# Pre-LN multi-head retention layer followed by a routed mixture-of-experts layer

A Trainium2 kernel in raw Bass, and a series of changes to it. Each change is traced through the code, then its result is given.

Two sequences of 1024 tokens are processed in eight blocks of 128, with a chunkwise retention state carried from block to block. Each compute engine runs its own `step(n, ...)`: the scalar engine normalises and copies, the tensor engine projects, scores and transposes, the vector engine takes statistics, rotations and routing, and the Pool engine takes powers, gates and key weights. Four ring banks `bankA` to `bankD` and four banks `bankU[b][par]` of PSUM are reused many times within a step. Every hand-over is a semaphore count written by hand, such as `x_nb`, `rot_add` or `ids_add`. After the last block a slot table sends gathered rows of `payload` through the experts, and the results are scattered to `out`.

## The inputs

The reference program's inputs, by name, type and shape:

~~~text
L0_attn_x: float32 [2, 1024, 128]
L0_attn_Wq: float32 [512, 128]
L0_attn_Wk: float32 [512, 128]
L0_attn_Wv: float32 [1024, 128]
L0_attn_Wg: float32 [1024, 128]
L0_attn_Wo: float32 [128, 1024]
L0_attn_gn_weight: float32 [1024]
L0_attn_gn_bias: float32 [1024]
L0_ffn_centroids: float32 [8, 128]
L0_ffn_ln_g: float32 [8, 128]
L0_ffn_ln_b: float32 [8, 128]
L0_ffn_W1: float32 [8, 128, 512]
L0_ffn_b1: float32 [8, 512]
L0_ffn_W2: float32 [8, 512, 128]
L0_ffn_b2: float32 [8, 128]
~~~

## The kernel

This version passes the check below. Parts that the changes do not touch are left out, as marked.

~~~python
from contextlib import ExitStack
import numpy as np
import concourse.bass as bass
from concourse import mybir
F32 = mybir.dt.float32
F32R = mybir.dt.float32r
I32 = mybir.dt.int32
U32 = mybir.dt.uint32
ALU = mybir.AluOpType
ACT = mybir.ActivationFunctionType
AX = mybir.AxisListType
ds = bass.ds
P = 128
B, T, HID = 2, 1024, 128
H, D, V = 8, 64, 128
NC = T // P
HP = H // 2
E, F = 8, 512
FC = F // P
EPS = 1e-5
NTOK = B * T
NT = NTOK // P
SLOTS = NT + E - 1
SLOTW = 24
QT = NT
RING = 4
PAD_ROW = 4096
_at = 0
def _col(n):
    global _at
    _at += n
    return slice(_at - n, _at)
C_ID = _col(P)
C_COS = _col(NC * D)
C_SIN = _col(NC * D)
C_GV = _col(H)
C_EPS = _col(H)
C_GCV = _col(HP * V)
C_MASK = _col(H * P)
C_PART = _col(1)
C_TRI = _col(P)
C_IOTA = _col(P)
C_SLOT = _col(SLOTW)
C_FIRST = _col(E)
C_STEP = _col(NT)
C_TOK = _col(NT)
C_ONES = _col(P)
C_ALL = _at
# ... lines 49 to 76 left out
def preln_retention_moe_kernel(nc, x_in, wqkvg_in, wo_in, gn_in, cen_in, lng_in, lnb_in,
                               w1_in, b1_in, w2_in, b2_in, const_in, out):
    ctx = ExitStack()
    with ctx:
        def sb(name, shape, dt=F32):
            return ctx.enter_context(nc.sbuf_tensor(name, shape, dt))
        def sem(name):
            return ctx.enter_context(nc.semaphore(name))
        payload = nc.dram_tensor("payload", (NTOK, 2 * HID), F32, kind="Internal").ap()
# ... lines 86 to 129 left out
        bankA, bankB, bankC, bankD = [ctx.enter_context(nc.psum_tensor(f"bank{c}", [P, 512], F32)) for c in "ABCD"]
        ring = [bankA, bankB, bankC, bankD]
        bankU = [[ctx.enter_context(nc.psum_tensor(f"bankU{b}{par}", [P, 512], F32)) for par in range(2)] for b in range(B)]
# ... lines 133 to 148 left out
        zero_u = sb("zero_u", [P, 2], U32)
        expert_i = sb("expert_i", [1, SLOTW], I32)
        sgf = sg[:, :, :, :].rearrange("p a h n -> p (a h n)")
        erow = sgf[:, 0:1024].rearrange("p (r n) -> p r n", r=RING)
        eout = sgf[:, 1024:1536].rearrange("p (r n) -> p r n", r=RING)
        resid = sgf[:, 1536:2048].rearrange("p (r n) -> p r n", r=RING)
        exT = sgf[:, 2048:2048 + 2 * P].rearrange("p (a t) -> p a t", a=2)
        hidT = sgf[:, 2560:3584].rearrange("p (a c t) -> p a c t", a=2, c=FC)
        w1_cur = sb("w1_cur", [P, 2, F])
        w2_cur = sb("w2_cur", [P, RING, F])
        b1_cur = sb("b1_cur", [P, RING, FC])
        ident = cst[:, C_ID]
        cos_t = cst[:, C_COS].rearrange("p (n d) -> p n d", d=D)
        sin_t = cst[:, C_SIN].rearrange("p (n d) -> p n d", d=D)
        mask_t = cst[:, C_MASK].rearrange("p (a n) -> p a n", a=2)
        x_in_sem = [sem(f"x_in_sem{i}") for i in range(2)]
        id_in = sem("id_in")
        c_in = [sem(f"c_in{i}") for i in range(2)]
        w_in = [sem(f"w_in{i}") for i in range(3)]
        small_in = sem("small_in")
        wo_in_sem = sem("wo_in_sem")
        w1_in_sem = sem("w1_in_sem")
        w2_in_sem = sem("w2_in_sem")
        b_in = [sem("b1_in_sem"), sem("b2_in_sem")]
        w_hi_done, w_lo_done = sem("w_hi_done"), sem("w_lo_done")
        x_var, x_rstd, x_nb = sem("x_var"), sem("x_rstd"), sem("x_nb")
        xn_done = sem("xn_done")
        xT_mm, xT_hi_done, xT_lo_done = sem("xT_mm"), sem("xT_hi_done"), sem("xT_lo_done")
        g_mm, sg_done = sem("g_mm"), sem("sg_done")
        qk_mm, rot_mul, rot_add = sem("qk_mm"), sem("rot_mul"), sem("rot_add")
        v_mm, v_done = sem("v_mm"), sem("v_done")
        qkT_mm, qkT_done = sem("qkT_mm"), sem("qkT_done")
        sc_mm, sc_done = sem("sc_mm"), sem("sc_done")
        u_mm, u_var, u_rstd, z_done = sem("u_mm"), sem("u_var"), sem("u_rstd"), sem("z_done")
        kg_done, decayed, st_mm, st_done = sem("kg_done"), sem("decayed"), sem("st_mm"), sem("st_done")
# ... lines 184 to 188 left out
        dve = sem("dve_chain")
        pool_init, pool_chain = sem("pool_init"), sem("pool_chain")
        chosen_done, rank_mm, rank_read, one_done, ids_mm, ids_add = (
            sem(n) for n in ("chosen_done", "rank_mm", "rank_read", "one_done", "ids_mm", "ids_add"))
        plan_done, table_done = sem("plan_done"), sem("table_done")
        row_placed = sem("row_placed")
        e_in = [sem(f"e_in{i}") for i in range(RING)]
        e_out = [sem(f"e_out{i}") for i in range(RING)]
        slots_mm = sem("slots_mm")
        ezT_mm, exT_done, w1_done, w2_done, h_mm, hid_done = (
            sem(n) for n in ("ezT_mm", "exT_done", "w1_done", "w2_done", "h_mm", "hid_done"))
        y_mm, eo_done, resid_done = (sem(n) for n in ("y_mm", "eo_done", "resid_done"))
        block = ctx.enter_context(nc.Block())
        @block.sync
        def _(sp):
            x_rows = x_in.rearrange("b (n p) d -> p b n d", p=P)
            for b in range(B):
                sp.dma_start(x_all[:, b, 0:2, :], x_rows[:, b, 0:2, :]).then_inc(x_in_sem[0], 16)
            sp.dma_start(cst[:, C_ID], const_in[:, C_ID]).then_inc(id_in, 16)
            for i in range(3):
                sp.dma_start(w_raw[:, 1024 * i:1024 * i + 1024], wqkvg_in[:, 1024 * i:1024 * i + 1024]).then_inc(w_in[i], 16)
            sp.dma_start(cst[:, P:C_GCV.start], const_in[:, P:C_GCV.start]).then_inc(c_in[0], 16)
            for b in range(B):
                sp.dma_start(x_all[:, b, 2:NC, :], x_rows[:, b, 2:NC, :]).then_inc(x_in_sem[1], 16)
            sp.dma_start(cst[:, C_GCV.start:C_ALL], const_in[:, C_GCV.start:C_ALL]).then_inc(c_in[1], 16)
            sp.dma_start(gn[:, :, :], gn_in).then_inc(small_in, 16)
            sp.dma_start(cen[:, :], cen_in).then_inc(small_in, 16)
            sp.dma_start(lng[:, :], lng_in).then_inc(small_in, 16)
            sp.dma_start(lnb[:, :], lnb_in).then_inc(small_in, 16)
            sp.dma_start(wo[:, :, :], wo_in).then_inc(wo_in_sem, 16)
            sp.dma_start(w1[:, :], w1_in).then_inc(w1_in_sem, 16)
            sp.dma_start(w2[:, :, :, :], w2_in).then_inc(w2_in_sem, 16)
            sp.dma_start(b1[:, :], b1_in).then_inc(b_in[0], 16)
            sp.dma_start(b2_rep[:, :], b2_in.partition_broadcast(P)).then_inc(b_in[1], 16)
            def store_rows(n):
                sp.wait_ge(rn_done, n)
                sp.wait_ge(rs_done, n)
                sp.dma_start(payload.rearrange("(b n p) c -> p b n c", b=B, p=P)[:, :, ds(n - 1, 1), :]
                             .rearrange("p b a c -> p b (a c)"), rows[:, :, :]).then_inc(pay_out, 16)
            with sp.Fori(1, NC + 1) as n:
                store_rows(n)
        @block.gpsimd
        def _(pool):
            chain = {"base": 0, "n": 0}
            def link(ins):
                chain["n"] += 1
                ins.then_inc(pool_chain, 1)
                pool.wait_ge(pool_chain, chain["base"] + chain["n"])
            pool.memset(half_row[:, :], -0.5).then_inc(pool_init, 1)
            pool.memset(zero_u[:, :], 0).then_inc(pool_init, 1)
            pool.wait_ge(pool_init, 2)
            def rstd(out_ap, in_ap):
                return pool.tensor_tensor(out_ap, in_ap, half_row[:, 0:in_ap.shape[1]], ALU.pow)
            def rstd_heads(n, b):
                pool.wait_ge(u_var, 2 * n + b + 1)
                link(rstd(rs_u[:, b, :], ve_u[:, b, :]))
                pool.tensor_tensor(nb_u[:, b, :], mean_u[:, b, :], rs_u[:, b, :], ALU.mult).then_inc(u_rstd, 1)
            def decay_state(n, b):
                pool.wait_ge(u_mm, 2 * n + b + 1)
                pool.tensor_tensor(state[:, b, :], state[:, b, :], cst[:, C_GCV], ALU.mult).then_inc(decayed, 1)
            def rotate(n, i):
                pool.wait_ge(rot_mul, 4 * n + i + 1)
                pool.tensor_tensor(rot[:, i, :], rot[:, i, :], rot_sin[:, i % 2, :], ALU.add).then_inc(rot_add, 1)
            def gate(n, j):
                pool.wait_ge(za_done, 4 * n + j + 1)
                y = yT[:, 2 * j:2 * j + 2, :].rearrange("p h n -> p (h n)")
                pool.tensor_tensor(y, y, sg[:, ds(n % 2, 1), 2 * j:2 * j + 2, :].rearrange("p a h n -> p (a h n)"),
                                   ALU.mult).then_inc(y_done, 1)
            def weigh_keys(n, b):
                pool.wait_ge(rot_add, 4 * n + 2 * b + 2)
                pool.tensor_tensor(kg[:, b, :].rearrange("p (h d) -> p h d", h=H),
                                   rot[:, 2 * b + 1, :].rearrange("p (h d) -> p h d", h=H),
                                   cst[:, C_GV].unsqueeze(2).broadcast_to([P, H, D]), ALU.mult).then_inc(kg_done, 1)
            def step(n, prev2, prev, cur, next1, next2):
                if prev:
                    gate(n - 1, 0)
                    gate(n - 1, 1)
                if next1:
                    for i in range(4):
                        rotate(n + 1, i)
                if prev:
                    gate(n - 1, 2)
                    gate(n - 1, 3)
                if cur:
                    rstd_heads(n, 0)
                    if prev and next1:
                        decay_state(n, 0)
                        decay_state(n, 1)
                    rstd_heads(n, 1)
                if prev:
                    pool.wait_ge(z_var, n)
                    rstd(rs_z, tmp_z[2]).then_inc(z_rstd, 1)
                    pool.wait_ge(z_rstd, 2 * n - 1)
                    link(pool.tensor_tensor(pool_z, rs_z, rs_z, ALU.mult))
                    link(pool.tensor_tensor(pool_z, pool_z, var_z, ALU.mult))
                    link(pool.tensor_tensor(pool_z, pool_z, eps_x[:, 0:B], ALU.add))
                    rstd(rs2_z, pool_z).then_inc(z_rstd, 1)
                    if prev2:
                        pool.wait_ge(pay_out, 16 * n - 16)
                    pool.wait_ge(z2_done, n)
                    pool.tensor_tensor(rows[:, :, 0:HID], x2[:, :, :], z2[:, :, :], ALU.add).then_inc(rs_done, 1)
                if next2:
                    for b in range(B):
                        pool.wait_ge(st_mm, 2 * n + b + 1)
                        weigh_keys(n + 1, b)
            for i, c in enumerate((slice(0, 2 * B), slice(2 * B, NT))):
                pool.wait_ge(x_var, i + 1)
                link(rstd(rs_x[:, c], ve_x[:, c]))
                pool.tensor_tensor(nb_x[:, c], mean_x[:, c], rs_x[:, c], ALU.mult).then_inc(x_nb, 1)
            for i in range(4):
                rotate(0, i)
            for b in range(B):
                weigh_keys(0, b)
            step(0, False, False, True, True, True)
            step(1, False, True, True, True, True)
            links = 3 + 2
            base = chain["n"]
            with pool.Fori(2, NC - 2) as n:
                chain.update(base=(n - 2) * links + base, n=0)
                step(n, True, True, True, True, True)
                assert chain["n"] == links, chain["n"]
            chain.update(base=(NC - 4) * links + base, n=0)
            step(NC - 2, True, True, True, True, False)
            step(NC - 1, True, True, True, False, False)
            step(NC, True, True, False, False, False)
            last_token = pool.to_reg(NTOK - 1)
            def place(k, j, which):
                pool.tensor_tensor(at[:, j + RING * which, which:which + 1], table[:, which, ds(k, 1)], zero_u[:, 0:1],
                                   ALU.add).then_inc(row_placed, 1)
            def gather(j):
                pool.indirect_dma_start(out=erow[:, j, :], out_offset=None, in_=payload,
                                        in_offset=bass.IndirectOffsetOnAxis(ap=at[:, j, 0:1], axis=0),
                                        bounds_check=last_token, oob_is_err=False).then_inc(e_in[j], 16)
            def scatter(j):
                pool.indirect_dma_start(out=out.rearrange("b t d -> (b t) d"), in_=eout[:, j, :], in_offset=None,
                                        out_offset=bass.IndirectOffsetOnAxis(ap=at[:, j + RING, 1:2], axis=0),
                                        bounds_check=last_token, oob_is_err=False).then_inc(e_out[j], 16)
            def tile(k, j, turn, has_prev, has_gather, has_place):
# ... lines 327 to 333 left out
                if not (isinstance(turn, int) and turn == 0):
                    pool.wait_ge(e_out[j], 16 * turn)
                pool.wait_ge(row_placed, 2 * k + 5 if has_place else k + SLOTS)
                place(k, j, 1)
                if has_gather:
# ... lines 339 to 356 left out
                tile(k, k % RING, k // RING, True, k + 4 < SLOTS, k + 5 < SLOTS)
            pool.wait_ge(row_placed, 2 * SLOTS)
            pool.wait_ge(eo_done, SLOTS)
            scatter((SLOTS - 1) % RING)
            for j in range(RING):
                pool.wait_ge(e_out[j], 16 * len(range(j, SLOTS, RING)))
        @block.scalar
        def _(act):
            def normalise_x(n):
                if isinstance(n, int) and n == 0:
                    act.wait_ge(x_nb, 1)
                else:
                    act.wait_ge(xT_mm, n)
                for b in range(B):
                    a = act.activation(xn[:, b, :], x_all[:, b, ds(n, 1), :].rearrange("p a d -> p (a d)"), ACT.Identity,
                                       scale=rs_x[:, ds(n * B + b, 1)], bias=nb_x[:, ds(n * B + b, 1)])
                a.then_inc(xn_done, 1)
            def x_high(n):
                act.wait_ge(xT_mm, n + 1)
                act.activation(xT_hi[:, :, :].rearrange("p b t -> p (b t)"), bankU[0][1][:, 0:B * P], ACT.Copy).then_inc(xT_hi_done, 1)
            def normalise_heads(n, b):
                act.wait_ge(u_rstd, 2 * n + b + 1)
                for h in range(H):
                    a = act.activation(z[:, b, h * V:(h + 1) * V], bankU[b][h % 2][:, (h // 2) * V:(h // 2 + 1) * V], ACT.Identity,
                                       scale=rs_u[:, b, h:h + 1], bias=nb_u[:, b, h:h + 1])
                a.then_inc(z_done, 1)
            def open_gate(n, prev2):
                for j in range(4):
                    act.wait_ge(g_mm, 4 * n + j + 1)
                    if prev2:
                        act.wait_ge(y_done, 4 * n - 7 + j)
                    act.activation(sg[:, ds(n % 2, 1), 2 * j:2 * j + 2, :].rearrange("p a h n -> p (a h n)"),
                                   ring[j][:, :], ACT.Silu).then_inc(sg_done, 1)
            def weigh_heads(n, j):
                act.wait_ge(zT_mm, 4 * n + 1 + j)
# ... lines 392 to 395 left out
            def copy_z2(n, bank):
                act.wait_ge(z2T_mm, n + 1)
                act.activation(z2T[:, :, :].rearrange("p b t -> p (b t)"), bank[:, 0:B * P], ACT.Copy).then_inc(z2T_done, 1)
            def copy_logits(n, bank):
                act.wait_ge(lg_mm, n + 1)
                act.activation(logit[:, :, :].rearrange("p b e -> p (b e)"), bank[:, 256:256 + B * E], ACT.Copy).then_inc(lg_done, 1)
            def copy_v(n):
                for i in range(4):
                    act.wait_ge(v_mm, 4 * n + i + 1)
                    act.activation(v_sb[:, i // 2, 512 * (i % 2):512 * (i % 2) + 512], ring[i][:, :], ACT.Copy).then_inc(v_done, 1)
            def copy_qk(n):
                for i in range(4):
                    act.wait_ge(qkT_mm, 4 * n + i + 1)
                    act.activation(qkT[:, i, :], ring[i][:, :], ACT.Copy).then_inc(qkT_done, 1)
            def step(n, prev2, prev, cur, next1, next2):
                if prev:
                    for j in range(4):
                        weigh_heads(n - 1, j)
                        if j == 1 and not cur:
                            copy_logits(n - 2, bankB)
                if next1:
                    open_gate(n + 1, prev)
                if next2:
                    normalise_x(n + 2)
                if cur:
                    normalise_heads(n, 0)
                if next1:
                    copy_v(n + 1)
                if prev and next1:
                    copy_z2(n - 1, bankU[0][0])
                if next2:
                    x_high(n + 2)
                if next1:
                    copy_qk(n + 1)
                if prev and next1:
                    copy_logits(n - 1, bankU[0][0])
                if cur:
                    normalise_heads(n, 1)
                if not next1:
                    copy_z2(n - 1, bankB)
                if not cur:
                    copy_logits(n - 1, bankB)
            normalise_x(0)
            for i in range(3):
                act.wait_ge(w_in[i], 16)
                act.activation(w_hi[:, 1024 * i:1024 * i + 1024], w_raw[:, 1024 * i:1024 * i + 1024], ACT.Copy).then_inc(w_hi_done, 1)
                if i == 0:
                    x_high(0)
            normalise_x(1)
            open_gate(0, False)
            copy_v(0)
            x_high(1)
            copy_qk(0)
            act.wait_ge(x_nb, 2)
            act.wait_ge(small_in, 64)
            step(0, False, False, True, True, True)
            step(1, False, True, True, True, True)
            with act.Fori(2, NC - 2) as n:
                step(n, True, True, True, True, True)
            step(NC - 2, True, True, True, True, False)
            step(NC - 1, True, True, True, False, False)
            step(NC, True, True, False, False, False)
            act.wait_ge(plan_done, 1)
            act.wait_ge(w1_in_sem, 16)
            def fetch_w1(k, j):
                e = act.value_load(expert_i[0:1, ds(k, 1)], min_val=0, max_val=E - 1)
                act.activation(w1_cur[:, j % 2, :], w1[:, ds(e * F, F)], ACT.Copy).then_inc(w1_done, 1)
            def tile(k, j, has_prev2, has_next2):
                act.wait_ge(w2_done, k + 1)
# ... lines 465 to 483 left out
        def _(pe):
            def split3(out_ap, l_hi, l_lo, r_hi, r_lo):
                pe.matmul(out_ap, l_hi, r_hi, start=True, stop=False)
                pe.matmul(out_ap, l_hi, r_lo, start=False, stop=False)
                return pe.matmul(out_ap, l_lo, r_hi, start=False, stop=True)
            def x_turn(n):
                pe.wait_ge(xn_done, n + 1)
                for b in range(B):
                    mm = pe.transpose(bankU[0][1][:, b * P:(b + 1) * P], xn[:, b, :], ident)
                mm.then_inc(xT_mm, 1)
# ... lines 494 to 499 left out
            def project_g(n, prev3):
                pe.wait_ge(xT_lo_done, n + 1)
                for j in range(4):
                    if not (isinstance(n, int) and n == 0):
                        pe.wait_ge(rot_mul, 4 * n + j + 1)
                        if j == 0 and prev3:
                            pe.wait_ge(rank_read, n - 2)
                    for c in (2 * j, 2 * j + 1):
                        s = slice(c * P, (c + 1) * P)
                        mm = split3(ring[j][:, (c % 2) * 256:(c % 2) * 256 + 256], w_hi[:, s], w_lo[:, s],
                                    xT_hi[:, :, :].rearrange("p b t -> p (b t)"), xT_lo[:, :, :].rearrange("p b t -> p (b t)"))
                    mm.then_inc(g_mm, 1)
            def project_v(n, prev3, prev2, prev):
                for i in range(4):
                    if not prev:
                        pe.wait_ge(rot_mul, 4 * n + i + 1)
                    elif i == 0:
                        if prev2:
                            pe.wait_ge(x2_done, n - 1)
                        else:
                            pe.wait_ge(sg_done, 4 * n + 1)
                    elif i < 3:
                        pe.wait_ge(st_done, 2 * n - 2 + i)
                    elif prev3:
                        pe.wait_ge(ids_add, n - 2)
                    else:
                        pe.wait_ge(sg_done, 4 * n + 4)
                    s = slice(2048 + 512 * (i % 2), 2560 + 512 * (i % 2))
                    split3(ring[i][:, :], xT_hi[:, i // 2, :], xT_lo[:, i // 2, :], w_hi[:, s], w_lo[:, s]).then_inc(v_mm, 1)
# ... lines 529 to 540 left out
            def turn_qk(n):
                for i in range(4):
                    pe.wait_ge(rot_add, 4 * n + i + 1)
                    pe.wait_ge(v_done, 4 * n + i + 1)
                    for p in range(HP):
                        mm = pe.transpose(ring[i][:, p * P:(p + 1) * P], rot[:, i, p * P:(p + 1) * P], ident)
                    mm.then_inc(qkT_mm, 1)
            def rank_tokens(n):
                pe.wait_ge(chosen_done, n + 1)
                o = bankA[:, 0:B * E]
                pe.matmul(o, cst[:, C_TRI], chosen.rearrange("p b e -> p (b e)"), start=True, stop=False)
                pe.matmul(o, cst[:, C_ONES], before.rearrange("p b e -> p (b e)"), start=False, stop=True).then_inc(rank_mm, 1)
            def spread_tokens(n):
                pe.wait_ge(one_done, n + 1)
                for b in range(B):
                    mm = pe.matmul(bankD[:, 0:P], one_tile[:, b, :, :].rearrange("p e q -> p (e q)"), one_row[:, b, :],
                                   start=(b == 0), stop=(b == B - 1))
                mm.then_inc(ids_mm, 1)
# ... lines 559 to 567 left out
            def project_out(n):
                pe.wait_ge(y_done, 4 * n + 4)
                for b in range(B):
                    for h in range(H):
                        mm = pe.matmul(bankA[:, b * HID:(b + 1) * HID], yT[:, h, b * P:(b + 1) * P], wo[:, h, :],
                                       start=(h == 0), stop=(h == H - 1))
                mm.then_inc(wo_mm, 1)
            def retain(n, b, prev):
                pe.wait_ge(sc_done, 4 * n + 2 * b + 2)
                if prev:
                    pe.wait_ge(za_done, 4 * n - 2 + 2 * b)
                    pe.wait_ge(st_done, 2 * n - 1 + b)
                for p in range(HP):
                    if prev:
                        for par in range(2):
                            hs = slice(par * D, (par + 1) * D)
                            pe.matmul(bankU[b][par][:, p * V:(p + 1) * V], qkT[hs, 2 * b, p * P:(p + 1) * P],
                                      state[hs, b, p * V:(p + 1) * V], start=True, stop=False)
                    for par in range(2):
                        h = 2 * p + par
                        mm = pe.matmul(bankU[b][par][:, p * V:(p + 1) * V], prob[:, b, par, p * P:(p + 1) * P],
                                       v_sb[:, b, h * V:(h + 1) * V], start=not prev, stop=True)
                mm.then_inc(u_mm, 1)
            def update_state(n, b):
                pe.wait_ge(kg_done, 2 * n + b + 1)
                pe.wait_ge(sg_done, 4 * n + 6 + b)
                for h in range(H):
                    par, p = h % 2, h // 2
                    mm = pe.matmul(ring[1 + b][par * D:(par + 1) * D, p * V:(p + 1) * V],
                                   kg[:, b, h * D:(h + 1) * D], v_sb[:, b, h * V:(h + 1) * V], start=True, stop=True)
                mm.then_inc(st_mm, 1)
            def turn_z2(n, bank):
                pe.wait_ge(z2_done, n + 1)
                for b in range(B):
                    mm = pe.transpose(bank[:, b * P:(b + 1) * P], z2[:, b, :], ident)
                mm.then_inc(z2T_mm, 1)
            def logits(n, bank):
                pe.wait_ge(z2T_done, n + 1)
                for b in range(B):
                    mm = pe.matmul(bank[:, 256 + b * E:256 + (b + 1) * E], z2T[:, b, :], cen[:, :], start=True, stop=True)
                mm.then_inc(lg_mm, 1)
            def step(n, prev2, prev, cur, next1, next2):
                if cur:
                    scores(n, 0)
                    scores(n, 1)
                if prev:
                    turn_z(n - 1, (n - 1 if cur else n - 2) if prev2 else None, next1)
                if next1:
                    project_qk(n + 1, sc_done, [4 * n + i + 1 for i in range(4)])
                if not cur:
                    logits(n - 2, bankB)
                if prev2:
                    if next1:
                        pe.wait_ge(rot_mul, 4 * n + 5)
                    elif cur:
                        pe.wait_ge(sc_done, 4 * n + 1)
                    else:
                        pe.wait_ge(x2_done, n - 1)
                    rank_tokens(n - 2)
                if cur:
                    retain(n, 0, prev)
                if next1:
                    project_g(n + 1, prev2)
                if cur:
                    retain(n, 1, prev)
                    if prev2:
                        if next1:
                            pe.wait_ge(sg_done, 4 * n + 8)
                        else:
                            pe.wait_ge(sc_done, 4 * n + 4)
                        spread_tokens(n - 2)
                if prev:
                    if next1:
                        pe.wait_ge(sg_done, 4 * n + 5)
                    else:
                        pe.wait_ge(rank_read, n - 1)
                    project_out(n - 1)
                if not cur:
                    pe.wait_ge(ids_add, n - 2)
                    spread_tokens(n - 2)
                if next1:
                    update_state(n, 0)
                    update_state(n, 1)
                    project_v(n + 1, prev2, prev, True)
                    if prev:
                        pe.wait_ge(z_done, 2 * n + 1)
                        turn_z2(n - 1, bankU[0][0])
                elif cur:
                    pe.wait_ge(sc_done, 4 * n + 2)
                    turn_z2(n - 1, bankB)
                else:
                    pe.wait_ge(lg_done, n - 1)
                    turn_z2(n - 1, bankB)
                    logits(n - 1, bankB)
                if next2:
                    pe.wait_ge(z_done, 2 * n + 1)
                    x_turn(n + 2)
                if next1:
                    turn_qk(n + 1)
                if next1 and prev:
                    logits(n - 1, bankU[0][0])
            pe.wait_ge(id_in, 16)
            x_turn(0)
            pe.wait_ge(w_lo_done, 1)
            project_g(0, False)
            pe.wait_ge(w_lo_done, 2)
            project_qk(0, sg_done, [1, 2, 3, 4])
            pe.wait_ge(w_lo_done, 3)
            project_v(0, False, False, False)
            x_turn(1)
            turn_qk(0)
            step(0, False, False, True, True, True)
            pe.wait_ge(c_in[1], 16)
            pe.wait_ge(small_in, 64)
            pe.wait_ge(wo_in_sem, 16)
            step(1, False, True, True, True, True)
            with pe.Fori(2, NC - 2) as n:
# ... lines 685 to 692 left out
            rank_tokens(NC - 1)
            pe.wait_ge(ids_add, NC - 1)
            spread_tokens(NC - 1)
            pe.wait_ge(plan_done, 1)
            pe.wait_ge(ids_add, NC)
            pe.matmul(bankC[:, 0:SLOTW], ids[:, :], slot_col[:, :], start=True, stop=True).then_inc(slots_mm, 1)
            def turn_rows(k, j, turn):
                pe.wait_ge(e_in[j], 16 * (turn + 1))
                if not (isinstance(k, int) and k < 2):
                    pe.wait_ge(exT_done, k - 1)
                pe.transpose([bankA, bankB][j % 2][:, 0:P], erow[:, j, HID:2 * HID], ident).then_inc(ezT_mm, 1)
# ... lines 704 to 737 left out
        def _(eng):
            chain = {"base": 0, "n": 0}
            def link(ins):
                chain["n"] += 1
                ins.then_inc(dve, 1)
                eng.wait_ge(dve, chain["base"] + chain["n"])
            def merge_stats(st, mean, tmp):
                eng.tensor_tensor(tmp[0], st[:, :, 1], st[:, :, 4], ALU.subtract)
                eng.tensor_tensor(tmp[1], st[:, :, 2], st[:, :, 5], ALU.add)
                link(eng.tensor_tensor(tmp[2], st[:, :, 1], st[:, :, 4], ALU.add))
                eng.tensor_scalar(mean, tmp[2], -0.5, None, ALU.mult)
                link(eng.tensor_tensor(tmp[0], tmp[0], tmp[0], ALU.mult))
                link(eng.scalar_tensor_tensor(out=tmp[1], in0=tmp[0], scalar=P / 4.0, in1=tmp[1], op0=ALU.mult, op1=ALU.add))
            def x_low(n):
                eng.wait_ge(xT_hi_done, n + 1)
                eng.tensor_tensor(xT_lo[:, :, :].rearrange("p b t -> p (b t)"), bankU[0][1][:, 0:B * P],
                                  xT_hi[:, :, :].rearrange("p b t -> p (b t)").bitcast(F32), ALU.subtract).then_inc(xT_lo_done, 1)
            def rotate(n, i, prev):
                eng.wait_ge(qk_mm, 4 * n + i + 1)
                src = ring[i][:, :].rearrange("p (h d) -> p h d", h=H)
                cos = cos_t[:, ds(n, 1), :].broadcast_to([P, H, D])
                if i % 2 and prev:
                    eng.wait_ge(kg_done, 2 * n - 1 + i // 2)
                eng.tensor_tensor(rot[:, i, :].rearrange("p (h d) -> p h d", h=H), src, cos, ALU.mult)
                if i >= 2:
                    eng.wait_ge(rot_add, 4 * n + i - 1)
                swapped = ring[i][:, :].rearrange("p (h s d) -> p h s d", h=H, s=2)[:, :, ::-1, :]
                sin = sin_t[:, ds(n, 1), :].rearrange("p a (s d) -> p a s d", s=2).broadcast_to([P, H, 2, D // 2])
                eng.tensor_tensor(rot_sin[:, i % 2, :].rearrange("p (h s d) -> p h s d", h=H, s=2), swapped, sin,
                                  ALU.mult).then_inc(rot_mul, 1)
            def head_stats(n, b):
                eng.wait_ge(u_mm, 2 * n + b + 1)
# ... lines 770 to 773 left out
                eng.scalar_tensor_tensor(out=ve_u[:, b, :], in0=tmp_u[1], scalar=1.0 / V, in1=cst[:, C_EPS],
                                         op0=ALU.mult, op1=ALU.add).then_inc(u_var, 1)
            def state_add(n, b, has_prev):
                eng.wait_ge(st_mm, 2 * n + b + 1)
# ... lines 778 to 781 left out
                else:
                    ins = eng.tensor_copy(state[:, b, :], bank[:, :])
                ins.then_inc(st_done, 1)
            def per_token(ap, n):
                return ap.unsqueeze(2).broadcast_to([P, B, n])
            def place_tokens(n):
                eng.wait_ge(rank_mm, n + 1)
                eng.tensor_tensor(placed, bankA[:, 0:B * E].rearrange("p (b e) -> p b e", b=B), chosen,
                                  ALU.mult).then_inc(rank_read, 1)
                eng.wait_ge(rank_read, n + 1)
                link(eng.tensor_reduce(rank, placed, AX.X, ALU.add))
# ... lines 793 to 800 left out
                eng.tensor_tensor(one_tile[:, :, :, :], placed.unsqueeze(3).broadcast_to([P, B, E, QT]),
                                  same_tile.unsqueeze(2).broadcast_to([P, B, E, QT]), ALU.mult).then_inc(one_done, 1)
            def add_tokens(n):
                eng.wait_ge(ids_mm, n + 1)
                eng.tensor_tensor(ids[:, :], ids[:, :], bankD[:, 0:P], ALU.add).then_inc(ids_add, 1)
            def choose(n):
                eng.wait_ge(lg_done, n + 1)
# ... lines 808 to 812 left out
                link(eng.tensor_tensor(chosen, eq, per_token(first, E), ALU.is_equal))
                eng.tensor_tensor(before[:, 1, :], before[:, 0, :], chosen[:, 0, :], ALU.add).then_inc(chosen_done, 1)
                eng.wait_ge(chosen_done, n + 1)
            def step(n, prev2, prev, cur, next1, next2):
                if cur:
                    for i in range(4):
                        eng.wait_ge(sc_mm, 4 * n + i + 1)
                        eng.tensor_tensor(prob[:, i // 2, i % 2, :], ring[i][:, :], mask_t[:, i % 2, :], ALU.mult).then_inc(sc_done, 1)
                if prev2:
                    choose(n - 2)
                if next1:
                    for i in range(4):
                        rotate(n + 1, i, True)
                if prev2:
                    place_tokens(n - 2)
                if cur:
                    head_stats(n, 0)
                    head_stats(n, 1)
                if prev2 and cur:
                    add_tokens(n - 2)
                if prev:
                    eng.wait_ge(wo_mm, n)
                    eng.tensor_tensor(x2[:, :, :], x_all[:, :, ds(n - 1, 1), :].rearrange("p b a d -> p b (a d)"),
                                      bankA[:, 0:B * HID].rearrange("p (b d) -> p b d", b=B), ALU.add).then_inc(x2_done, 1)
                    eng.wait_ge(x2_done, n)
                    for b in range(B):
                        ins = eng.bn_stats(st_z[:, b, :], x2[:, b, :])
                    link(ins)
                if next1:
                    state_add(n, 0, prev)
                if prev:
                    merge_stats(st_z, mean_z, tmp_z)
                    eng.tensor_scalar(var_z, tmp_z[1], 1.0 / P, None, ALU.mult)
                    eng.tensor_scalar(tmp_z[2], tmp_z[1], 1.0 / P, EPS, ALU.mult, ALU.add).then_inc(z_var, 1)
                if next1:
                    state_add(n, 1, prev)
                if prev:
                    eng.wait_ge(z_rstd, 2 * n - 1)
                    for b in range(B):
                        ins = eng.tensor_scalar(z2[:, b, :], x2[:, b, :], mean_z[:, b:b + 1], rs_z[:, b:b + 1], ALU.add, ALU.mult)
                    ins.then_inc(z2_done, 1)
                    eng.wait_ge(z2_done, n)
                    if not cur:
                        add_tokens(n - 2)
                    if prev2:
                        eng.wait_ge(pay_out, 16 * n - 16)
                    eng.wait_ge(z_rstd, 2 * n)
                    for b in range(B):
                        ins = eng.tensor_scalar(rows[:, b, HID:2 * HID], z2[:, b, :], rs2_z[:, b:b + 1], None, ALU.mult)
                    ins.then_inc(rn_done, 1)
                if next2:
                    x_low(n + 2)
            def x_stats(i, n0, n1):
                eng.wait_ge(x_in_sem[i], 16 * B)
                for n in range(n0, n1):
                    for b in range(B):
                        ins = eng.bn_stats(st_x[:, n * B + b, :], x_all[:, b, n, :])
                link(ins)
                c = slice(n0 * B, n1 * B)
                merge_stats(st_x[:, c, :], mean_x[:, c], [t[:, c] for t in tmp_x])
                eng.tensor_scalar(ve_x[:, c], tmp_x[1][:, c], 1.0 / P, EPS, ALU.mult, ALU.add).then_inc(x_var, 1)
            eng.memset(eps_x, EPS)
            eng.memset(ids[:, :], 0.0)
            eng.memset(route[:, :], 0.0)
            x_stats(0, 0, 2)
            for i in range(3):
                eng.wait_ge(w_hi_done, i + 1)
                s = slice(1024 * i, 1024 * i + 1024)
                eng.tensor_tensor(w_lo[:, s], w_raw[:, s], w_hi[:, s].bitcast(F32), ALU.subtract).then_inc(w_lo_done, 1)
                if i == 0:
                    x_low(0)
            x_stats(1, 2, NC)
            eng.wait_ge(c_in[0], 16)
            eng.wait_ge(c_in[1], 16)
            for i in range(4):
                rotate(0, i, False)
            x_low(1)
            step(0, False, False, True, True, True)
            step(1, False, True, True, True, True)
            links = 5 + 4 + 2 * 4 + 6
            base = chain["n"]
            with eng.Fori(2, NC - 2) as n:
                chain.update(base=(n - 2) * links + base, n=0)
                step(n, True, True, True, True, True)
                assert chain["n"] == links, chain["n"]
            chain.update(base=(NC - 4) * links + base, n=0)
            step(NC - 2, True, True, True, True, False)
# ... lines 900 to 914 left out
            link(eng.scalar_tensor_tensor(out=col, in0=passed, scalar=float(QT), in1=used, op0=ALU.mult, op1=ALU.add))
            eng.tensor_scalar(slot_col[:, :], col, cst[:, C_PART], None, ALU.is_equal).then_inc(plan_done, 1)
            add_tokens(NC - 1)
            eng.wait_ge(slots_mm, 1)
            link(eng.tensor_scalar(empty, bankC[:, 0:SLOTW], 0.0, float(PAD_ROW), ALU.is_equal, ALU.mult))
            eng.tensor_scalar(table[:, 0, :], bankC[:, 0:SLOTW], -1.0, 0.0, ALU.add, ALU.max)
            eng.scalar_tensor_tensor(out=table[:, 1, :], in0=bankC[:, 0:SLOTW], scalar=-1.0, in1=empty, op0=ALU.add,
                                     op1=ALU.add).then_inc(table_done, 1)
            eng.wait_ge(w2_in_sem, 16)
            for s in b_in:
                eng.wait_ge(s, 16)
            def take_rows(k, j, turn, e):
                eng.wait_ge(ezT_mm, k + 1)
                eng.tensor_scalar(exT[:, j % 2, :], [bankA, bankB][j % 2][:, 0:P], lng[:, ds(e, 1)], lnb[:, ds(e, 1)],
                                  ALU.mult, ALU.add).then_inc(exT_done, 1)
                if not (isinstance(k, int) and k < RING):
                    eng.wait_ge(eo_done, k - 3)
                eng.wait_ge(e_in[j], 16 * (turn + 1))
                eng.tensor_tensor(resid[:, j, :], erow[:, j, 0:HID], b2_rep[:, ds(e * HID, HID)], ALU.add).then_inc(resid_done, 1)
            def fetch_w2(j, e):
                eng.tensor_copy(w2_cur[:, j, :], w2[:, :, :, :].rearrange("p e c d -> p (e c d)")[:, ds(e * F, F)])
                eng.tensor_copy(b1_cur[:, j, :], b1[:, ds(e * FC, FC)]).then_inc(w2_done, 1)
            def finish(k, j):
                eng.wait_ge(y_mm, k + 1)
                eng.wait_ge(resid_done, k + 1)
                eng.tensor_tensor(eout[:, j, :], bankU[1][j % 2][:, 0:HID], resid[:, j, :], ALU.add).then_inc(eo_done, 1)
            def expert(k):
                return eng.value_load(expert_i[0:1, ds(k, 1)], min_val=0, max_val=E - 1)
# ... lines 943 to 968 left out
def kernel(L0_attn_x, L0_attn_Wq, L0_attn_Wk, L0_attn_Wv, L0_attn_Wg, L0_attn_Wo, L0_attn_gn_weight, L0_attn_gn_bias,
# ... lines 970 to 972 left out
    def a(v):
        return np.asarray(v)
# ... lines 975 to 990 left out
    args = [nc.dram_tensor(f"in_{n}", v.shape, mybir.dt.from_np(v.dtype), kind="ExternalInput").ap() for n, v in ins.items()]
    out = nc.dram_tensor("out", (B, T, HID), F32, kind="ExternalOutput").ap()
# ... lines 993 to 996 left out
~~~

## The check

Each version is built for the chip and then run in the instruction-level simulator with its race detector on. The run must end, and the outputs must be finite and agree with the reference within bounds. A version can fail by a data race (a PSUM bank conflict among them), a semaphore race, a deadlock, NaN or inf, wrong values, a read of memory that it has not written, or a refusal by the build. The simulator fills memory that was never written with NaN and refuses most reads of bytes that still belong to an earlier tile.

## Change 1, to the kernel above

~~~diff
--- before.py
+++ after.py
@@ -161,8 +161,7 @@
         cos_t = cst[:, C_COS].rearrange("p (n d) -> p n d", d=D)
         sin_t = cst[:, C_SIN].rearrange("p (n d) -> p n d", d=D)
         mask_t = cst[:, C_MASK].rearrange("p (a n) -> p a n", a=2)
-        x_in_sem = [sem(f"x_in_sem{i}") for i in range(2)]
-        id_in = sem("id_in")
+        x_in_sem = sem("x_in_sem")
         c_in = [sem(f"c_in{i}") for i in range(2)]
         w_in = [sem(f"w_in{i}") for i in range(3)]
         small_in = sem("small_in")
@@ -201,15 +200,11 @@
         block = ctx.enter_context(nc.Block())
         @block.sync
         def _(sp):
-            x_rows = x_in.rearrange("b (n p) d -> p b n d", p=P)
-            for b in range(B):
-                sp.dma_start(x_all[:, b, 0:2, :], x_rows[:, b, 0:2, :]).then_inc(x_in_sem[0], 16)
-            sp.dma_start(cst[:, C_ID], const_in[:, C_ID]).then_inc(id_in, 16)
+            sp.dma_start(x_all[:, :, :, :], x_in.rearrange("b (n p) d -> p b n d", p=P)).then_inc(x_in_sem, 16)
             for i in range(3):
                 sp.dma_start(w_raw[:, 1024 * i:1024 * i + 1024], wqkvg_in[:, 1024 * i:1024 * i + 1024]).then_inc(w_in[i], 16)
-            sp.dma_start(cst[:, P:C_GCV.start], const_in[:, P:C_GCV.start]).then_inc(c_in[0], 16)
-            for b in range(B):
-                sp.dma_start(x_all[:, b, 2:NC, :], x_rows[:, b, 2:NC, :]).then_inc(x_in_sem[1], 16)
+                if i == 0:
+                    sp.dma_start(cst[:, 0:C_GCV.start], const_in[:, 0:C_GCV.start]).then_inc(c_in[0], 16)
             sp.dma_start(cst[:, C_GCV.start:C_ALL], const_in[:, C_GCV.start:C_ALL]).then_inc(c_in[1], 16)
             sp.dma_start(gn[:, :, :], gn_in).then_inc(small_in, 16)
             sp.dma_start(cen[:, :], cen_in).then_inc(small_in, 16)
@@ -291,10 +286,9 @@
                     for b in range(B):
                         pool.wait_ge(st_mm, 2 * n + b + 1)
                         weigh_keys(n + 1, b)
-            for i, c in enumerate((slice(0, 2 * B), slice(2 * B, NT))):
-                pool.wait_ge(x_var, i + 1)
-                link(rstd(rs_x[:, c], ve_x[:, c]))
-                pool.tensor_tensor(nb_x[:, c], mean_x[:, c], rs_x[:, c], ALU.mult).then_inc(x_nb, 1)
+            pool.wait_ge(x_var, 1)
+            link(rstd(rs_x, ve_x))
+            pool.tensor_tensor(nb_x, mean_x, rs_x, ALU.mult).then_inc(x_nb, 1)
             for i in range(4):
                 rotate(0, i)
             for b in range(B):
@@ -446,7 +440,6 @@
             copy_v(0)
             x_high(1)
             copy_qk(0)
-            act.wait_ge(x_nb, 2)
             act.wait_ge(small_in, 64)
             step(0, False, False, True, True, True)
             step(1, False, True, True, True, True)
@@ -666,7 +659,7 @@
                     turn_qk(n + 1)
                 if next1 and prev:
                     logits(n - 1, bankU[0][0])
-            pe.wait_ge(id_in, 16)
+            pe.wait_ge(c_in[0], 16)
             x_turn(0)
             pe.wait_ge(w_lo_done, 1)
             project_g(0, False)
@@ -862,26 +855,22 @@
                     ins.then_inc(rn_done, 1)
                 if next2:
                     x_low(n + 2)
-            def x_stats(i, n0, n1):
-                eng.wait_ge(x_in_sem[i], 16 * B)
-                for n in range(n0, n1):
-                    for b in range(B):
-                        ins = eng.bn_stats(st_x[:, n * B + b, :], x_all[:, b, n, :])
-                link(ins)
-                c = slice(n0 * B, n1 * B)
-                merge_stats(st_x[:, c, :], mean_x[:, c], [t[:, c] for t in tmp_x])
-                eng.tensor_scalar(ve_x[:, c], tmp_x[1][:, c], 1.0 / P, EPS, ALU.mult, ALU.add).then_inc(x_var, 1)
             eng.memset(eps_x, EPS)
             eng.memset(ids[:, :], 0.0)
-            eng.memset(route[:, :], 0.0)
-            x_stats(0, 0, 2)
+            eng.wait_ge(x_in_sem, 16)
+            for b in range(B):
+                for n in range(NC):
+                    ins = eng.bn_stats(st_x[:, b * NC + n, :], x_all[:, b, n, :])
+            link(ins)
+            merge_stats(st_x[:, :, :], mean_x, tmp_x)
+            eng.tensor_scalar(ve_x, tmp_x[1], 1.0 / P, EPS, ALU.mult, ALU.add).then_inc(x_var, 1)
+            link(eng.memset(route[:, :], 0.0))
             for i in range(3):
                 eng.wait_ge(w_hi_done, i + 1)
                 s = slice(1024 * i, 1024 * i + 1024)
                 eng.tensor_tensor(w_lo[:, s], w_raw[:, s], w_hi[:, s].bitcast(F32), ALU.subtract).then_inc(w_lo_done, 1)
                 if i == 0:
                     x_low(0)
-            x_stats(1, 2, NC)
             eng.wait_ge(c_in[0], 16)
             eng.wait_ge(c_in[1], 16)
             for i in range(4):
~~~

The change loads `x_all` in one DMA, computes its statistics in one pass with columns ordered `b * NC + n`, and loads `ident` under `c_in[0]`. Two things are to be checked: whether `ident` has landed before the first transpose in `x_turn(0)`, and whether `normalise_x` takes from `rs_x` and `nb_x` the column that belongs to the block it reads from `x_all`.

`C_ID` is the first `_col(P)` call, so `ident` is columns 0 to 127 of `cst`. The load `cst[:, 0:C_GCV.start]` carries them, and `pe.wait_ge(c_in[0], 16)` stands before `x_turn(0)`. The first place holds.

`bn_stats` now writes `st_x[:, b * NC + n, :]` with `NC` = 8. `merge_stats`, `ve_x`, `rs_x` and `nb_x` all work column by column, so that order reaches the scalar engine. `normalise_x` is untouched and still takes `ds(n * B + b, 1)` with `B` = 2. The two indices agree only where 2n + b = 8b + n, that is for b = 0, n = 0 and for b = 1, n = 7.

The other 14 of 16 blocks take foreign statistics. Block 0 of sequence 1 reads column 1, which belongs to block 1 of sequence 0, while its own lie in column 8. All 16 columns are written before `x_nb` reaches 1, so every value is finite and nothing stalls. `xn` is shifted and scaled by other tokens' mean and deviation, and the outputs computed from it are wrong.

Verdict: it gives wrong values.

Result: the version gave wrong values.

~~~text
output 0 (2, 1024, 128): relative error 4.775e-02 (under 2e-2 is asked for); farthest at (1, 199, 86): -1.7037047147750854 for 2.4504361152648926
~~~

## Change 2, to the kernel above

~~~diff
--- before.py
+++ after.py
@@ -161,8 +161,7 @@
         cos_t = cst[:, C_COS].rearrange("p (n d) -> p n d", d=D)
         sin_t = cst[:, C_SIN].rearrange("p (n d) -> p n d", d=D)
         mask_t = cst[:, C_MASK].rearrange("p (a n) -> p a n", a=2)
-        x_in_sem = [sem(f"x_in_sem{i}") for i in range(2)]
-        id_in = sem("id_in")
+        x_in_sem = sem("x_in_sem")
         c_in = [sem(f"c_in{i}") for i in range(2)]
         w_in = [sem(f"w_in{i}") for i in range(3)]
         small_in = sem("small_in")
@@ -201,15 +200,11 @@
         block = ctx.enter_context(nc.Block())
         @block.sync
         def _(sp):
-            x_rows = x_in.rearrange("b (n p) d -> p b n d", p=P)
-            for b in range(B):
-                sp.dma_start(x_all[:, b, 0:2, :], x_rows[:, b, 0:2, :]).then_inc(x_in_sem[0], 16)
-            sp.dma_start(cst[:, C_ID], const_in[:, C_ID]).then_inc(id_in, 16)
+            sp.dma_start(x_all[:, :, :, :], x_in.rearrange("b (n p) d -> p b n d", p=P)).then_inc(x_in_sem, 16)
             for i in range(3):
                 sp.dma_start(w_raw[:, 1024 * i:1024 * i + 1024], wqkvg_in[:, 1024 * i:1024 * i + 1024]).then_inc(w_in[i], 16)
-            sp.dma_start(cst[:, P:C_GCV.start], const_in[:, P:C_GCV.start]).then_inc(c_in[0], 16)
-            for b in range(B):
-                sp.dma_start(x_all[:, b, 2:NC, :], x_rows[:, b, 2:NC, :]).then_inc(x_in_sem[1], 16)
+                if i == 0:
+                    sp.dma_start(cst[:, 0:C_GCV.start], const_in[:, 0:C_GCV.start]).then_inc(c_in[0], 16)
             sp.dma_start(cst[:, C_GCV.start:C_ALL], const_in[:, C_GCV.start:C_ALL]).then_inc(c_in[1], 16)
             sp.dma_start(gn[:, :, :], gn_in).then_inc(small_in, 16)
             sp.dma_start(cen[:, :], cen_in).then_inc(small_in, 16)
@@ -291,10 +286,9 @@
                     for b in range(B):
                         pool.wait_ge(st_mm, 2 * n + b + 1)
                         weigh_keys(n + 1, b)
-            for i, c in enumerate((slice(0, 2 * B), slice(2 * B, NT))):
-                pool.wait_ge(x_var, i + 1)
-                link(rstd(rs_x[:, c], ve_x[:, c]))
-                pool.tensor_tensor(nb_x[:, c], mean_x[:, c], rs_x[:, c], ALU.mult).then_inc(x_nb, 1)
+            pool.wait_ge(x_var, 1)
+            link(rstd(rs_x, ve_x))
+            pool.tensor_tensor(nb_x, mean_x, rs_x, ALU.mult).then_inc(x_nb, 1)
             for i in range(4):
                 rotate(0, i)
             for b in range(B):
@@ -369,7 +363,7 @@
                     act.wait_ge(xT_mm, n)
                 for b in range(B):
                     a = act.activation(xn[:, b, :], x_all[:, b, ds(n, 1), :].rearrange("p a d -> p (a d)"), ACT.Identity,
-                                       scale=rs_x[:, ds(n * B + b, 1)], bias=nb_x[:, ds(n * B + b, 1)])
+                                       scale=rs_x[:, ds(b * NC + n, 1)], bias=nb_x[:, ds(b * NC + n, 1)])
                 a.then_inc(xn_done, 1)
             def x_high(n):
                 act.wait_ge(xT_mm, n + 1)
@@ -446,7 +440,6 @@
             copy_v(0)
             x_high(1)
             copy_qk(0)
-            act.wait_ge(x_nb, 2)
             act.wait_ge(small_in, 64)
             step(0, False, False, True, True, True)
             step(1, False, True, True, True, True)
@@ -666,7 +659,7 @@
                     turn_qk(n + 1)
                 if next1 and prev:
                     logits(n - 1, bankU[0][0])
-            pe.wait_ge(id_in, 16)
+            pe.wait_ge(c_in[0], 16)
             x_turn(0)
             pe.wait_ge(w_lo_done, 1)
             project_g(0, False)
@@ -862,26 +855,22 @@
                     ins.then_inc(rn_done, 1)
                 if next2:
                     x_low(n + 2)
-            def x_stats(i, n0, n1):
-                eng.wait_ge(x_in_sem[i], 16 * B)
-                for n in range(n0, n1):
-                    for b in range(B):
-                        ins = eng.bn_stats(st_x[:, n * B + b, :], x_all[:, b, n, :])
-                link(ins)
-                c = slice(n0 * B, n1 * B)
-                merge_stats(st_x[:, c, :], mean_x[:, c], [t[:, c] for t in tmp_x])
-                eng.tensor_scalar(ve_x[:, c], tmp_x[1][:, c], 1.0 / P, EPS, ALU.mult, ALU.add).then_inc(x_var, 1)
             eng.memset(eps_x, EPS)
             eng.memset(ids[:, :], 0.0)
-            eng.memset(route[:, :], 0.0)
-            x_stats(0, 0, 2)
+            eng.wait_ge(x_in_sem, 16)
+            for b in range(B):
+                for n in range(NC):
+                    ins = eng.bn_stats(st_x[:, b * NC + n, :], x_all[:, b, n, :])
+            link(ins)
+            merge_stats(st_x[:, :, :], mean_x, tmp_x)
+            eng.tensor_scalar(ve_x, tmp_x[1], 1.0 / P, EPS, ALU.mult, ALU.add).then_inc(x_var, 1)
+            link(eng.memset(route[:, :], 0.0))
             for i in range(3):
                 eng.wait_ge(w_hi_done, i + 1)
                 s = slice(1024 * i, 1024 * i + 1024)
                 eng.tensor_tensor(w_lo[:, s], w_raw[:, s], w_hi[:, s].bitcast(F32), ALU.subtract).then_inc(w_lo_done, 1)
                 if i == 0:
                     x_low(0)
-            x_stats(1, 2, NC)
             eng.wait_ge(c_in[0], 16)
             eng.wait_ge(c_in[1], 16)
             for i in range(4):
~~~

The change loads `x_all` in one DMA, computes its statistics in one pass, and indexes them by `b * NC + n` in both `bn_stats` and `normalise_x`. Two things are to be checked: whether each column that `normalise_x` reads holds the statistics of its own block, and whether the single increments of `x_var` and `x_nb` satisfy and order every remaining reader of `rs_x` and `nb_x`.

`bn_stats` reads `x_all[:, b, n, :]` into `st_x[:, b * NC + n, :]`, filling columns 0 to 15 for b below 2 and n below 8. `merge_stats`, `ve_x`, `rs_x` and `nb_x` act on each column alone. `normalise_x` pairs `x_all[:, b, ds(n, 1), :]` with `ds(b * NC + n, 1)` for scale and bias, the same formula, so each block meets its own mean and deviation.

`x_var` rises once, on the write of `ve_x` over all columns, and the Pool engine waits for 1. Its `rstd(rs_x, ve_x)` is linked, so `pool_chain` is awaited before the `nb_x` product, whose completion raises `x_nb` to 1. `normalise_x(0)` waits for 1 and is the scalar engine's first call. With `act.wait_ge(x_nb, 2)` gone, no line asks for a second count, and every later `normalise_x` follows that wait in one program.

The other loads are covered as well. The vector engine waits for 16 on the single `x_all` load before `bn_stats`, and `x_turn(0)` waits for `c_in[0]`, whose load starts at column 0 and includes `ident`.

Verdict: it passes the check.

Result: the version passed the check.

## Change 3, to the kernel above

~~~diff
--- before.py
+++ after.py
@@ -666,7 +666,7 @@
                     turn_qk(n + 1)
                 if next1 and prev:
                     logits(n - 1, bankU[0][0])
-            pe.wait_ge(id_in, 16)
+            pe.wait_ge(c_in[0], 16)
             x_turn(0)
             pe.wait_ge(w_lo_done, 1)
             project_g(0, False)
~~~

The change makes the tensor engine wait on `c_in[0]` instead of `id_in` before `x_turn(0)`. Two things are to be checked: whether a full count on `c_in[0]` guarantees that the `C_ID` columns behind `ident` have landed, and whether the DMA that increments `c_in[0]` can complete without any work that follows `x_turn(0)`.

`c_in[0]` counts the load of `cst[:, P:C_GCV.start]`, which starts just past `ident`. The `C_ID` columns travel in an earlier DMA that raises `id_in`, and nothing waits for `id_in` any longer. The order must therefore come from the DMA engines.

Both loads are issued by `sp`, the `C_ID` one first, and both span 128 partitions. The Trainium skill's page "DMA: Bandwidth & Descriptors" says that a 128-partition transfer runs on 16 engines, that each engine consumes its ring in order, and that its semaphore increment lands only after every earlier write from that engine. A count of 16 on `c_in[0]` is one increment from each of the 16 engines. Each of those follows that engine's share of `ident`, so `ident` has landed. A later load on fewer engines would not give this.

In `sync`, all loads are issued with no wait among them; the first `sp.wait_ge` is in `store_rows`. The `c_in[0]` load needs nothing from `x_turn(0)`, so the tensor engine's wait ends and no circle arises.

Verdict: it passes the check.

Result: the version passed the check.

## Change 4, to the kernel above

~~~diff
--- before.py
+++ after.py
@@ -291,10 +291,9 @@
                     for b in range(B):
                         pool.wait_ge(st_mm, 2 * n + b + 1)
                         weigh_keys(n + 1, b)
-            for i, c in enumerate((slice(0, 2 * B), slice(2 * B, NT))):
-                pool.wait_ge(x_var, i + 1)
-                link(rstd(rs_x[:, c], ve_x[:, c]))
-                pool.tensor_tensor(nb_x[:, c], mean_x[:, c], rs_x[:, c], ALU.mult).then_inc(x_nb, 1)
+            pool.wait_ge(x_var, 1)
+            link(rstd(rs_x, ve_x))
+            pool.tensor_tensor(nb_x, mean_x, rs_x, ALU.mult).then_inc(x_nb, 1)
             for i in range(4):
                 rotate(0, i)
             for b in range(B):
~~~

The change replaces the two-part loop over `rs_x` and `nb_x` on the Pool engine with one pass over all columns after `x_var` reaches 1. Two things are to be checked: whether every column of `ve_x` and `mean_x` has been written when that pass reads it, and whether `x_nb` reaches every count that the scalar engine waits for.

`x_stats(0, 0, 2)` works on `c = slice(n0 * B, n1 * B)`, columns 0 to 3, and its last instruction writes `ve_x[:, c]` and raises `x_var` to 1. The Pool engine passes `pool.wait_ge(x_var, 1)` and `rstd(rs_x, ve_x)` then reads all 16 columns of `ve_x`.

Columns 4 to 15 are written by `x_stats(1, 2, NC)`, which follows `eng.wait_ge(w_hi_done, i + 1)` on the vector engine. The scalar engine raises `w_hi_done` only after `normalise_x(0)`, which waits for `x_nb` at 1. The Pool engine raises `x_nb` only after this pass. So the second statistics cannot start before the pass has read, and 12 of the 16 columns are unwritten memory in every schedule. The read fails there.

There is a second fault: `x_nb` now rises once, while the scalar engine still has `act.wait_ge(x_nb, 2)`, which would park forever. That line comes after `normalise_x(0)`, which itself needs the pass to have finished, so the unwritten read is met first.

Verdict: it reads memory that it has not written, or goes out of bounds.

Result: the version read memory that it had not written, or went out of bounds.

~~~text
RuntimeError: Attempt to read data for sbuf tensor small (id: 39) accessed memory that's partially uninitialized
~~~
